# A change to a kernel

A Trainium2 kernel in raw Bass. Each change is traced through the code before it is run; then its result is given, and at the end why.

## The inputs

From the reference program:

~~~python
kernel_name = 'mk_early_fusion_d1_tok_img768_r4_62c36d'
~~~

The reference program's inputs, by name, type and shape:

~~~text
x: float32 [4, 32, 128, 128]
txt: float32 [4, 128, 192]
L0_tok_conv_w: float32 [128, 32, 8, 8]
L0_tok_conv_b: float32 [128]
L0_tok_ln1_g: float32 [2, 128]
L0_tok_ln1_b: float32 [2, 128]
L0_tok_qkv_w: float32 [2, 128, 1536]
L0_tok_out_w: float32 [2, 512, 128]
L0_tok_out_b: float32 [2, 128]
L0_tok_ln2_g: float32 [2, 128]
L0_tok_ln2_b: float32 [2, 128]
L0_tok_ff1_w: float32 [2, 128, 512]
L0_tok_ff1_b: float32 [2, 512]
L0_tok_ff2_w: float32 [2, 512, 128]
L0_tok_ff2_b: float32 [2, 128]
L0_tok_lnf_g: float32 [128]
L0_tok_lnf_b: float32 [128]
L0_tok_head_w: float32 [128, 192]
L0_tok_head_b: float32 [192]
L0_attn_g: float32 [512, 512]
L0_attn_attention_mask: float32 [1, 512]
L0_attn_Wq: float32 [192, 192]
L0_attn_bq: float32 [192]
L0_attn_Wv: float32 [192, 192]
L0_attn_bv: float32 [192]
L0_ffn_norm_scale: float32 [192]
L0_ffn_gate_w: float32 [16, 192]
L0_ffn_gate_b: float32 [16]
L0_ffn_mlp1_w: float32 [16, 768, 192]
L0_ffn_mlp1_b: float32 [16, 768]
L0_ffn_mlp2_w: float32 [16, 192, 384]
L0_ffn_mlp2_b: float32 [16, 192]
~~~

## The kernel

This version passes the check below. Parts that the changes do not touch are left out, as marked.

~~~python
import concourse.bass as bass
from concourse import mybir
from contextlib import ExitStack
import math
P = 128
NB, NPIX, D, KT = 4, 256, 128, 16
NT_IMG = NB * NPIX // P
LAYERS, INNER, HD, MLP = 2, 512, 64, 512
NPAIR = INNER // P
C, NH, DH = 192, 12, 16
NT = 12
KEYB = 12
QS = 1536
CB = C - P
QG = 4
QW = QS // QG
STK = 52
STKW = 68
ROW2 = 64
E, TOPK, FF = 16, 4, 384
BUCKET = QS + P
SPARE = E * BUCKET
MT = (TOPK * QS - E) // P + E
NSPARE = MT - TOPK * NT
COMB = C
TOKEN = C + E
RW = C + E + 1
DUMP = NT * P
LANE = [("conv", 0)]
# ... lines 30 to 32 left out
FIRST_LANE = LANE + [("S0", 0), ("S1", 0), ("S2", 0)]
TEXT_LANE = [("N", 0), ("PT", 0), ("PP", 0)]
def schedule():
    lanes = [(len(LANE) - 5 + i, TEXT_LANE, None, (6 * i + 2, 6 * i + 5)) for i in range(2)]
    lanes += [(b, LANE if b else FIRST_LANE, b, (3 * b, 3 * b + 1)) for b in range(NB)]
    return [(*lane[slot - start], b, tiles) for slot in range(len(LANE) + NB - 1)
            for start, lane, b, tiles in lanes if 0 <= slot - start < len(lane)]
NORMS = ("conv", "C", "D2", "H", "N")
ACC_JOBS = {"conv": 2, "A": 2, "K": 1, "C": 2, "D2": 2, "H": 2, "PP": 2}
ACT_JOBS = {"T": 1, "A": 2, "D1": 2, "PT": 1}
TOK_ACC = sum(ACC_JOBS.get(_s, 0) for _s, *_ in schedule())
def fusion_kernel(nc, patches, conv_w, cols, rows, qkv_w, out_w, ff1_w, ff2_w, head_w, txt,
                  wqv_a, wqv_b, gate_a, gate_b, nscale, w1_a, w1_b, w2, b2, out, xs):
    f32, f16, i32, u32 = mybir.dt.float32, mybir.dt.float16, mybir.dt.int32, mybir.dt.uint32
    ALU, ACT, AX = mybir.AluOpType, mybir.ActivationFunctionType, mybir.AxisListType
    ctx = ExitStack()
    with ctx:
        def sb(name, shape, dt=f32):
            return ctx.enter_context(nc.sbuf_tensor(name, shape, dt))
        def sem(name):
            return ctx.enter_context(nc.semaphore(name))
        ps = ctx.enter_context(nc.psum_tensor("ps", [P, 8 * 512], f32))
        def bank(i):
            return ps[:, i * 512:(i + 1) * 512]
        big = sb("big", [P, E * 2 * 768 + E * 3 * C])
        at = [0]
        def carve(n):
            at[0] += n
            return big[:, at[0] - n:at[0]]
# ... lines 62 to 77 left out
        mid = sb("mid", [P, 8448 + NH * STKW])
# ... lines 79 to 91 left out
        wqva_sb = mid[:, 6144:6528]
        wqvb_sb = mid[0:CB + 1, 6528:6912]
        hnT_both = mid[:, 6912:7424].rearrange("p (s n) -> p s n", s=2)
        hnT = [hnT_both[:, s, :] for s in range(2)]
        h_nrm = [mid[:, 7424 + 192 * i:7616 + 192 * i] for i in range(2)]
        rows_sb = mid[:, 7808:7808 + 5 * D]
        done_e = mid[0:1, 0:MT * E].rearrange("p (j e) -> p j e", j=MT)
        done_t = mid[0:1, MT * E:2 * MT * E].rearrange("p (j e) -> p j e", j=MT)
        over = mid[:, 2 * MT * E:2 * MT * E + E * NT].rearrange("p (e t) -> p e t", e=E)
        ej, sj, rowj, tmpj = [mid[0:1, 2304 + MT * i:2304 + MT * (i + 1)] for i in range(4)]
        combT = mid[0:E, 2560:2560 + NT * P]
        b2_sb = mid[0:E, 4096:4096 + C]
        iota_j = mid[0:1, 8448:8448 + MT]
        edges = mid[:, 8512:8512 + NT]
        xt = [mid[:, 6272 + i * RW:6272 + (i + 1) * RW] for i in range(2)]
        w_all = mid[:, 6720:6720 + MT]
        tok_all = mid[:, 6784:6784 + MT]
        tok_idx = [mid[:, 6848 + i:6849 + i].bitcast(u32) for i in range(2)]
        xtT = [mid[:, 384 + i * 256:640 + i * 256] for i in range(2)]
# ... lines 111 to 120 left out
        ident = sb("ident", [P, P])
        ident16 = sb("ident16", [P, P], f16)
        ones = sb("ones", [P, P])
        tri = sb("tri", [P, P])
        zero_rows = sb("zero_rows", [P, RW])
# ... lines 126 to 129 left out
        token_no = sb("token_no", [P, NT])
        bucket0 = sb("bucket0", [P, E])
# ... lines 132 to 140 left out
        cnt, tiles_e, ends = [qn[:, 16 * i:16 * i + 16] for i in range(3)]
# ... lines 142 to 152 left out
        ej_i, row_i = [o_nrm[0:1, MT * i:MT * (i + 1)].bitcast(i32) for i in range(2)]
        pad0_i = mid[0:1, 8528:8528 + E].bitcast(i32)
# ... lines 155 to 161 left out
        bank_mark = sb("bank_mark", [P, 1])
# ... lines 163 to 169 left out
        slot_e = sb("slot_e", [P, E])
        slot_oh = sb("slot_oh", [P, TOPK, E])
        comb_all = sb("comb_all", [P, NT, E])
# ... lines 173 to 198 left out
        stack_ready, tr_ready, tr_taken = sem("stack_ready"), sem("tr_ready"), sem("tr_taken")
# ... lines 200 to 202 left out
        onrm_ready, h_ready = sem("onrm_ready"), sem("h_ready")
        lmv_ready, lrstd_ready = sem("lmv_ready"), sem("lrstd_ready")
        ms_ready, rms_ready = sem("ms_ready"), sem("rms_ready")
        t_ready, mask_ready, slots_ready, rows_out = (sem("t_ready"), sem("mask_ready"), sem("slots_ready"),
                                                      sem("rows_out"))
        base_ready = sem("base_ready")
        plan_ready = sem("plan_ready")
        cnt_ready = sem("cnt_ready")
        pads_out = sem("pads_out")
        x_in, x_read = [sem("x_in0"), sem("x_in1")], sem("x_read")
        b2_in, xT_ones, x_copied = sem("b2_in"), sem("xT_ones"), sem("x_copied")
        xT_ready = sem("xT_ready")
        h_done, glu_ready, lin_ready, sig_ready = sem("h_done"), sem("glu_ready"), sem("lin_ready"), sem("sig_ready")
# ... lines 216 to 220 left out
        combT_psum, combT_ready = sem("combT_psum"), sem("combT_ready")
        bias_psum, bias_added = sem("bias_psum"), sem("bias_added")
        out_init, plan_consts = sem("out_init"), sem("plan_consts")
        NCONST = 18
        TR7 = 7
        def tr_base(r):
            return r * TR7 + 6
        def held_wait(eng, s, value):
            if not isinstance(value, int):
                value = eng.snap(value)
                eng.wait_ge(consts_ready, NCONST)
            eng.wait_ge(s, value)
        class Chain:
            def __init__(self, eng, s):
                self.eng, self.sem, self.base, self.n = eng, s, 0, 0
            def __call__(self, ins, held=False):
                self.n += 1
                ins.then_inc(self.sem, 1)
                (held_wait if held else type(self.eng).wait_ge)(self.eng, self.sem, self.base + self.n)
            def rebase(self, base):
                self.base, self.n = base, 0
        DVE_STEPS = 22
        POOL_STEPS = 2
        block = ctx.enter_context(nc.Block())
        @block.sync
        def _(sp):
# ... lines 247 to 250 left out
            for dst, src, s in ((rows_sb, rows[:, 0:5 * D].broadcast_to([P, 5 * D]), rows_in), (cols_sb[:], cols, cols_in),
# ... lines 252 to 255 left out
                                (headb_sb, rows[:, 5 * D:5 * D + C].broadcast_to([P, C]), headb_in)):
                sp.dma_start(dst, src).then_inc(s, 16)
            for dst, src in ((wqva_sb, wqv_a), (wqvb_sb, wqv_b), (gatea_sb[:], gate_a), (gateb_sb[:], gate_b),
                             (nscale_sb[:], nscale.broadcast_to([P, C]))):
                sp.dma_start(dst, src).then_inc(small_in, 16)
            for b in range(NB):
                sp.dma_start(h_res[:, 3 * b + 2, :], txt[b]).then_inc(small_in, 16)
            sp.wait_ge(acc_taken, TOK_ACC)
            for e in range(0, E, 4):
                sp.dma_start(w1a_sb[:, e * 768:(e + 4) * 768], w1_a[:, e * 768:(e + 4) * 768]).then_inc(w_in, 16)
                sp.dma_start(w1b_sb[0:CB + 1, e * 768:(e + 4) * 768], w1_b[:, e * 768:(e + 4) * 768]).then_inc(w_in, 16)
                sp.dma_start(w2_sb[:, e * 3 * C:(e + 4) * 3 * C], w2[:, e * 3 * C:(e + 4) * 3 * C]).then_inc(w_in, 16)
            sp.wait_ge(cnt_ready, 1)
            for e in range(E):
                first = sp.value_load(pad0_i[0:1, e:e + 1], min_val=0, max_val=SPARE - 2 * P)
                sp.dma_start(xs[bass.ds(first, 2 * P), :].rearrange("(t p) c -> p t c", p=P),
                             zero_rows[:].unsqueeze(1).broadcast_to([P, 2, RW])).then_inc(pads_out, 16)
            sp.wait_ge(probs_used, NT * KEYB)
            sp.dma_start(b2_sb, b2).then_inc(b2_in, 16)
            sp.wait_ge(rows_out, 16 * (TOPK * NT + 2))
            sp.wait_ge(plan_ready, 1)
            def load_rows(j, r, free=True):
                if free:
                    sp.wait_ge(x_read, j - 1)
                    sp.wait_ge(x_copied, j - 1)
                row = sp.value_load(row_i[0:1, bass.ds(j, 1)], min_val=0, max_val=SPARE + (NSPARE - 1) * P)
                sp.dma_start(xt[r], xs[bass.ds(row, P), :]).then_inc(x_in[r], 16)
            load_rows(0, 0, False)
            load_rows(1, 1, False)
# ... lines 285 to 289 left out
        def _(pool):
# ... lines 291 to 320 left out
            def ln_rstd(i, n):
                pool.wait_ge(mv_ready, i + 1)
                step(nc.gpsimd.tensor_scalar(vps[:, 0:n], mv[:, 0:n, 1], 1e-5, None, ALU.add))
                nc.gpsimd.tensor_tensor(rstd[:, 0:n], vps[:, 0:n], nhalf[:, 0:n], ALU.pow).then_inc(rstd_ready, 1)
            def norm_root(n):
                pool.wait_ge(ss_ready, n + 1)
                nc.gpsimd.tensor_tensor(nrm[:], ss[:], phalf[:, 0:NH], ALU.pow).then_inc(nrm_ready, 1)
# ... lines 328 to 359 left out
            def head_v(n, r):
                nc.gpsimd.tensor_copy(vhead[r][:, :, 0:DH], qv[:, :, bass.ds(n * DH + C, DH)]).then_inc(vhead_ready, 1)
            def route(r, par):
                pool.wait_ge(onrm_ready, r + 1)
                hr = h_res[:, bass.ds(r, 1), :].rearrange("p a c -> p (a c)")
                nc.gpsimd.tensor_tensor(hr, hr, o_nrm[:], ALU.add).then_inc(h_ready, 1)
            def route2(r, par):
                hr = h_res[:, bass.ds(r, 1), :].rearrange("p a c -> p (a c)")
                held_wait(pool, lmv_ready, r + 1)
                step(nc.gpsimd.tensor_scalar(vps[:, 0:1], mv[:, 0, 1:2], 1e-5, None, ALU.add))
                nc.gpsimd.tensor_tensor(rstd[:, 0:1], vps[:, 0:1], nhalf[:, 0:1], ALU.pow).then_inc(lrstd_ready, 1)
                held_wait(pool, ms_ready, r + 1)
                step(nc.gpsimd.tensor_scalar(mse[:], ms[:], 1.0 / C, 1e-5, ALU.mult, ALU.add))
                nc.gpsimd.tensor_tensor(rms[:], mse[:], nhalf[:, 0:1], ALU.pow).then_inc(rms_ready, 1)
                nc.gpsimd.tensor_tensor(hr, hr, ln[:], ALU.add).then_inc(base_ready, 1)
            def scatter(r, par):
                held_wait(pool, gd_ready, r + 1)
                nc.gpsimd.tensor_tensor(wexp[:], euler[:], gd[:], ALU.pow).then_inc(wexp_ready, 1)
                held_wait(pool, slots_ready, r + 1)
                for k in range(TOPK):
                    nc.gpsimd.indirect_dma_start(
                        xs[:, :], bass.IndirectOffsetOnAxis(ap=slot_u[:, k:k + 1], axis=0),
                        t_row[:], None).then_inc(rows_out, 16)
            def pool_head(n, r, par, first, last, prep2=True):
                if not first:
                    route(r, 1 - par)
                if not last:
                    if not first:
                        pool.wait_ge(oacc_ready, n)
                    head_v(n + 1, 1 - par)
                if not first:
                    route2(r, 1 - par)
                if not last and prep2:
                    norm_root(n + 2)
                if not first:
                    scatter(r, 1 - par)
# ... lines 396 to 401 left out
                    pool_head(i * 2 + (1 + p), i * 2 + p, 1 - p, False, False)
                    assert step.n == POOL_STEPS, step.n
            step.rebase(before + 8 * POOL_STEPS)
            pool_head(NT - 3, NT - 4, 1, False, False)
            pool_head(NT - 2, NT - 3, 0, False, False, prep2=False)
            pool.wait_ge(tr_taken, tr_base(NT - 2))
            nc.gpsimd.iota(iota_j, pattern=[[1, MT]], base=0, channel_multiplier=0,
                           allow_small_or_imprecise_dtypes=True).then_inc(plan_consts, 1)
            pool.wait_ge(plan_consts, 1)
            nc.gpsimd.iota(edges, pattern=[[P, NT]], base=0, channel_multiplier=0,
                           allow_small_or_imprecise_dtypes=True).then_inc(plan_consts, 1)
            pool_head(NT - 1, NT - 2, 1, False, True)
            route(NT - 1, 1)
            route2(NT - 1, 1)
            pool.wait_ge(pads_out, 16 * E)
            scatter(NT - 1, 1)
            def expert(j, r, added=None):
                if added is not None:
                    pool.wait_ge(y_out, added * 16)
                    pool.wait_ge(y_psum, added + 1)
                pool.wait_ge(sig_ready, j + 1)
                pool.wait_ge(prod_ready, j + 1)
                nc.gpsimd.tensor_tensor(actv[r], prod[r], sig[r], ALU.mult).then_inc(actv_ready, 1)
            def add_rows(j, r):
                held_wait(pool, y_ready2, j + 1)
                nc.gpsimd.indirect_dma_start(
                    out[:, :], bass.IndirectOffsetOnAxis(ap=tok_idx[r], axis=0), yt[r], None,
                    compute_op=ALU.add).then_inc(y_out, 16)
            expert(0, 0)
            expert(1, 1)
# ... lines 432 to 448 left out
        def _(pe):
            acc, acts, kts = [0], [0], [0]
            def acc_job():
                if acc[0] >= 2:
                    pe.wait_ge(acc_taken, acc[0] - 1)
                acc[0] += 1
                return bank((acc[0] - 1) % 2)
            def act_job():
                if acts[0] >= 2:
                    pe.wait_ge(act_taken, acts[0] - 1)
                acts[0] += 1
                return bank(2 + (acts[0] - 1) % 2)
            b7 = bank(7)
            b7h = bank(7).bitcast(f16)
            def stacks(g, n, job):
                if not isinstance(job, int) or job:
                    pe.wait_ge(tr_taken, job)
                if g == 0:
                    pe.wait_ge(stack_ready, n + 1)
                for s in range(8):
                    k = 8 * g + s
                    src = key_tok[:, k, :] if k < NH else qry_tok[:, k - NH, :]
                    last = nc.tensor.transpose(b7h[0:STKW, s * P:(s + 1) * P], src, ident16[:])
                last.then_inc(tr_ready, 1)
# ... lines 473 to 627 left out
            SETS = [ps[:, 0:QS], ps[:, QS:2 * QS]]
            oacc = bank(6)
            def scores(n_par, kb, s):
                if s is not None:
                    pe.wait_ge(probs_ready, s)
                for c, keys, qrys, row in ((0, keysT, qrysT, 0), (1, keysT2, qrysT2, ROW2), (2, keysT, qrysT, 0)):
                    last = nc.tensor.matmul(SETS[kb % 2][:, c * 512:(c + 1) * 512], keys[n_par][:, kb * P:(kb + 1) * P],
                                            qrys[n_par][:, c * 512:(c + 1) * 512], start=True, stop=True,
                                            tile_position=(row, 0))
                last.then_inc(scores_ready, 1)
            def weighted(n, par, kb):
                if kb == 0:
                    pe.wait_ge(vhead_ready, n + 1)
                    pe.wait_ge(oacc_ready, n)
                pe.wait_ge(probs_ready, n * KEYB + (kb + 1))
                for g in range(QG):
                    last = nc.tensor.matmul(oacc[32 * g:32 * g + 32, 0:QW], vhead[par][:, kb, :],
                                            probs[kb % 3][:, g * QW:(g + 1) * QW], start=(kb == 0),
                                            stop=(kb == KEYB - 1), tile_position=(0, 32 * g))
                last.then_inc(probs_used, 1)
            def out_transpose(r, job):
                pe.wait_ge(tr_taken, job)
                pe.wait_ge(oacc_ready, r + 1)
                for c in range(3):
                    last = nc.tensor.transpose(b7[:, c * P:(c + 1) * P], o_acc[:, c * P:(c + 1) * P], ident[:])
                last.then_inc(tr_ready, 1)
            def t_transpose(r, par, job):
                pe.wait_ge(tr_taken, job)
                pe.wait_ge(t_ready, r + 1)
                nc.tensor.transpose(b7[:, 0:P], t_row[:, 0:P], ident[:])
                nc.tensor.transpose(b7[0:CB, P:2 * P], t_row[:, P:C], ident[:]).then_inc(tr_ready, 1)
            def logits(job):
                pe.wait_ge(tr_taken, job)
                nc.tensor.matmul(b7[:, 0:E], tT[:, 0:P], gatea_sb[:], start=True, stop=False)
                nc.tensor.matmul(b7[:, 0:E], tT[0:CB + 1, P:2 * P], gateb_sb[:], start=False, stop=True).then_inc(tr_ready, 1)
            def ranks(r, job):
                pe.wait_ge(tr_taken, job)
                pe.wait_ge(mask_ready, r + 1)
                nc.tensor.matmul(b7[:, 0:E], tri[:], mask[:], start=True, stop=False)
                nc.tensor.matmul(b7[:, 0:E], ones[:], seen[:], start=False, stop=True).then_inc(tr_ready, 1)
            def counts(tiles, job):
                pe.wait_ge(tr_taken, job)
                pe.wait_ge(slots_ready, tiles)
                nc.tensor.matmul(b7[:, 0:E], ones[:], seen[:], start=True, stop=True).then_inc(tr_ready, 1)
            def pe_head(n, r, par, first, last):
                base = 3 if first else tr_base(r)
                for kb in range(KEYB):
                    if kb + 2 < KEYB:
                        scores(par, kb + 2, n * KEYB + (kb + 1))
                    elif not last:
                        if kb + 2 == KEYB:
                            pe.wait_ge(tr_taken, base + (3 if first else 4))
                        scores(1 - par, kb + 2 - KEYB, n * KEYB + (kb + 1))
                    weighted(n, par, kb)
                    if first:
                        if kb in (5, 7, 9):
                            stacks((kb - 5) // 2, n + 1, base + (kb - 5) // 2)
                    elif not last:
                        if kb == 1: out_transpose(r, base)
                        if kb == 2: stacks(0, n + 1, base + 1)
                        if kb == 4: stacks(1, n + 1, base + 2)
                        if kb == 5: stacks(2, n + 1, base + 3)
                        if kb == 7: t_transpose(r, 1 - par, base + 4)
                        if kb == 8: logits(base + 5)
                        if kb == 10: ranks(r, base + 6)
                    else:
                        if kb == 1: out_transpose(r, base)
                        if kb == 4: t_transpose(r, 1 - par, base + 1)
                        if kb == 5: logits(base + 2)
                        if kb == 6: ranks(r, base + 3)
                        if kb == 7: counts(NT - 1, base + 4)
            pe.wait_ge(acc_taken, TOK_ACC)
            pe.wait_ge(tr_taken, 3)
            scores(0, 0, None)
            scores(0, 1, None)
            pe_head(0, None, 0, True, False)
            with pe.Fori(0, 4) as i:
                for p in (0, 1):
                    pe_head(i * 2 + (1 + p), i * 2 + p, 1 - p, False, False)
            pe_head(NT - 3, NT - 4, 1, False, False)
            pe_head(NT - 2, NT - 3, 0, False, False)
            pe_head(NT - 1, NT - 2, 1, False, True)
            base = tr_base(NT - 2) + 5
            out_transpose(NT - 1, base)
            t_transpose(NT - 1, 1, base + 1)
            logits(base + 2)
            ranks(NT - 1, base + 3)
            counts(NT, base + 4)
            for t in range(NT):
                last = nc.tensor.transpose(ps[0:E, t * P:(t + 1) * P], comb_all[:, t, :], ident[:])
            last.then_inc(combT_psum, 1)
            pe.wait_ge(combT_ready, 1)
            pe.wait_ge(b2_in, 16)
            for t in range(NT):
                o = bank(t // 2)[:, (t % 2) * C:(t % 2) * C + C]
                nc.tensor.matmul(o, combT[:, t * P:(t + 1) * P], b2_sb, start=True, stop=True).then_inc(bias_psum, 1)
            pe.wait_ge(w_in, 16 * 12)
            pe.wait_ge(plan_ready, 1)
            pe.wait_ge(tr_taken, base + 5)
            pe.wait_ge(bias_added, NT // 2)
            def x_transpose(j, r, n_loaded):
                pe.wait_ge(x_in[r], n_loaded)
                o = bank(7 * r)
                nc.tensor.transpose(o[:, 0:P], xt[r][:, 0:P], ident[:])
                nc.tensor.transpose(o[0:CB, P:2 * P], xt[r][:, P:C], ident[:]).then_inc(x_read, 1)
            def mlp1(j, r, wait=True):
                ex = pe.value_load(ej_i[0:1, bass.ds(j, 1)], min_val=0, max_val=E - 1)
                pe.wait_ge(xT_ready, j + 1)
                if wait:
                    pe.wait_ge(lin_ready, j - 1)
                for half in range(2):
                    o = bank(1 + 2 * half + r)[:, 0:FF]
                    nc.tensor.matmul(o, xtT[r][:, 0:P], w1a_sb[:, bass.ds(ex * 768 + half * FF, FF)], start=True, stop=False)
                    nc.tensor.matmul(o, xtT[r][0:CB + 1, P:2 * P], w1b_sb[0:CB + 1, bass.ds(ex * 768 + half * FF, FF)],
                                     start=False, stop=True).then_inc(h_done, 1)
            def act_transpose(j, r, wait=True):
                pe.wait_ge(actv_ready, j + 1)
                if wait:
                    pe.wait_ge(aT_ready, j)
                for c in range(3):
                    last = nc.tensor.transpose(bank(5)[:, c * P:(c + 1) * P], actv[r][:, c * P:(c + 1) * P], ident[:])
                last.then_inc(aT_psum, 1)
            def mlp2(j, r, wait=True):
                ex = pe.value_load(ej_i[0:1, bass.ds(j, 1)], min_val=0, max_val=E - 1)
                pe.wait_ge(aT_ready, j + 1)
                if wait:
                    pe.wait_ge(y_sb, j)
                for c in range(3):
                    last = nc.tensor.matmul(bank(6)[:, 0:C], actT[r][:, c * P:(c + 1) * P],
                                            w2_sb[:, bass.ds((ex * 3 + c) * C, C)], start=(c == 0), stop=(c == 2))
                last.then_inc(y_psum, 1)
# ... lines 759 to 797 left out
        def _(act):
            acts = [0]
            def act_job():
                acts[0] += 1
                act.wait_ge(act_ready, acts[0])
                return bank(2 + (acts[0] - 1) % 2)
            act.wait_ge(cols_in, 16)
            kts, trks, acc, half = 0, 0, 0, {}
            for stage, l, b, tiles in schedule():
# ... lines 807 to 841 left out
                if stage == "PT":
                    src = act_job().rearrange("p (s n) -> p s n", s=2)
                    nc.scalar.activation(hnT_both[:, :, 0:P], src[:, :, 0:P], ACT.Identity)
                    nc.scalar.activation(hnT_both[0:CB, :, P:2 * P], src[0:CB, :, P:2 * P], ACT.Identity).then_inc(act_taken, 1)
                acc += ACC_JOBS.get(stage, 0)
            SETS = [ps[:, 0:QS], ps[:, QS:2 * QS]]
            def act_head(n):
                for kb in range(KEYB):
                    act.wait_ge(scores_ready, n * KEYB + (kb + 1))
                    if not isinstance(n, int) or n * KEYB + kb >= 3:
                        act.wait_ge(probs_used, n * KEYB + kb - 2)
                    nc.scalar.activation(probs[kb % 3], SETS[kb % 2], ACT.Exp, scale=0.5).then_inc(probs_ready, 1)
                    if kb == 0 and not (isinstance(n, int) and n == 0):
                        sums_copy(n)
            def sums_copy(n):
                act.wait_ge(probs_used, n * KEYB)
                nc.scalar.activation(o_acc[:], bank(6)[:, 0:QW], ACT.Identity).then_inc(oacc_ready, 1)
            act_head(0)
            with act.Fori(1, NT) as i:
                act_head(i)
            sums_copy(NT)
            act.wait_ge(combT_psum, 1)
            nc.scalar.activation(combT, ps[0:E, 0:NT * P], ACT.Identity).then_inc(combT_ready, 1)
            act.wait_ge(plan_ready, 1)
            def x_copy(j, r):
                ex = act.value_load(ej_i[0:1, bass.ds(j, 1)], min_val=0, max_val=E - 1)
                act.wait_ge(x_read, j + 1)
                o = bank(7 * r)
                nc.scalar.activation(xtT[r][:, 0:P], o[:, 0:P], ACT.Identity)
                nc.scalar.activation(xtT[r][0:CB, P:2 * P], o[0:CB, P:2 * P], ACT.Identity).then_inc(xT_ready, 1)
                nc.scalar.activation(w_all[:, bass.ds(j, 1)], xt[r][:, bass.ds(ex + COMB, 1)], ACT.Identity)
                nc.scalar.activation(tok_all[:, bass.ds(j, 1)], xt[r][:, TOKEN:RW].bitcast(u32),
                                     ACT.Identity).then_inc(x_copied, 1)
            def sigmoid(j, r):
                act.wait_ge(glu_ready, j + 1)
                nc.scalar.activation(sig[r], glu[r], ACT.Sigmoid, scale=1.702).then_inc(sig_ready, 1)
            def y_tile(j, r, wait=True):
                act.wait_ge(y_psum, j + 1)
                if wait:
                    act.wait_ge(y_out, j * 16 - 16)
                act.wait_ge(x_copied, j + 1)
                nc.scalar.activation(yt[r], bank(6)[:, 0:C], ACT.Identity, scale=w_all[:, bass.ds(j, 1)]).then_inc(y_sb, 1)
                nc.scalar.activation(tok_idx[r], tok_all[:, bass.ds(j, 1)], ACT.Identity).then_inc(y_ready2, 1)
# ... lines 885 to 915 left out
        def _(dve):
            step = Chain(dve, dve_step)
            acc, lns = [0], [0]
            def acc_job():
                acc[0] += 1
                dve.wait_ge(acc_ready, acc[0])
                return bank((acc[0] - 1) % 2)
# ... lines 923 to 935 left out
            def image_norm(b):
                layer_norm([x_res[:, 2 * b + s, :] for s in range(2)], [x_nrm[:, 2 * b + s, :] for s in range(2)])
            b7 = bank(7)
            b7h = bank(7).bitcast(f16)
            def heads(ap):
                return ap.rearrange("p (h d) -> p h d", h=NH)
            def per_head(ap):
                return ap.unsqueeze(2).broadcast_to([P, NH, DH])
            def prep_squares(n):
                qh = qv[:, bass.ds(n, 1), 0:C].rearrange("p a c -> p (a c)")
                step(nc.vector.tensor_tensor(sq[:], qh, qh, ALU.mult))
                nc.vector.reduce_sum(ss[:], heads(sq[:]), AX.X).then_inc(ss_ready, 1)
# ... lines 948 to 967 left out
                def heads_of(t, order):
                    return t[par].rearrange(order, h=NH)
# ... lines 970 to 1073 left out
            def output(r, job):
                dve.wait_ge(tr_ready, job + 1)
                src = b7[:, 0:QW].rearrange("p (c g d) -> p c g d", c=3, g=QG)
                step(nc.vector.reciprocal(o_rec[:].unsqueeze(3), src[:, :, :, 16:17]))
                dst = o_nrm[:].rearrange("p (g c d) -> p c g d", g=QG, c=3)
                nc.vector.tensor_tensor(dst, src[:, :, :, 0:DH], o_rec[:].unsqueeze(3).broadcast_to([P, 3, QG, DH]),
                                        ALU.mult).then_inc(onrm_ready, 1)
                nc.vector.tensor_copy(bank_mark[:], ones[:, 0:1]).then_inc(tr_taken, 1)
            def norm_stats(r, par):
                hr = h_res[:, bass.ds(r, 1), :].rearrange("p a c -> p (a c)")
                dve.wait_ge(h_ready, r + 1)
                step(nc.vector.bn_stats(stat[:, 0, :], hr))
                nc.vector.memset(bank_mark[:], 0.0)
                nc.vector.bn_aggr(mv[:, 0, :], stat[:, 0, :]).then_inc(lmv_ready, 1)
            def norm_square(r, par):
                hr = h_res[:, bass.ds(r, 1), :].rearrange("p a c -> p (a c)")
                dve.wait_ge(lrstd_ready, r + 1)
                dve.wait_ge(lmv_ready, r + 1)
                step(nc.vector.tensor_scalar(ln[:], hr, mv[:, 0, 0:1], rstd[:, 0:1], ALU.subtract, ALU.mult))
                step(nc.vector.tensor_tensor(sq[:], ln[:], ln[:], ALU.mult))
                nc.vector.reduce_sum(ms[:], sq[:], AX.X).then_inc(ms_ready, 1)
            def norm_rows(r, par):
                dve.wait_ge(rms_ready, r + 1)
                dve.wait_ge(rows_out, r * (16 * TOPK) + 32)
                nc.vector.scalar_tensor_tensor(t_row[:, 0:C], ln[:], rms[:], nscale_sb[:], ALU.mult,
                                               ALU.mult).then_inc(t_ready, 1)
                nc.vector.tensor_copy(t_row[:, TOKEN:RW].bitcast(u32), token_no[:, bass.ds(r, 1)])
            def tT_copy(job):
                dve.wait_ge(tr_ready, job + 1)
                nc.vector.tensor_copy(tT[:, 0:P], b7[:, 0:P])
                nc.vector.tensor_copy(tT[0:CB, P:2 * P], b7[0:CB, P:2 * P]).then_inc(tr_taken, 1)
            def choose(r, job):
                dve.wait_ge(tr_ready, job + 1)
                nc.vector.tensor_copy(logit[:], b7[:, 0:E]).then_inc(tr_taken, 1)
                held_wait(dve, tr_taken, job + 1)
                step(nc.vector.max(top8[:], logit[:]))
                nc.vector.tensor_scalar(gd[:], top8[:, 0:TOPK], top8[:, 0:1], None, ALU.subtract).then_inc(gd_ready, 1)
                step(nc.vector.max_index(top_i[:], top8[:], logit[:]))
                step(nc.vector.tensor_copy(top_f[:], top_i[:, 0:TOPK]))
                step(nc.vector.tensor_tensor(onehot[:], iota_e[:].unsqueeze(1).broadcast_to([P, TOPK, E]),
                                             top_f[:].unsqueeze(2).broadcast_to([P, TOPK, E]), ALU.is_equal))
                nc.vector.reduce_sum(mask[:], onehot[:].rearrange("p k e -> p e k"), AX.X).then_inc(mask_ready, 1)
            def place(r, par, job):
                dve.wait_ge(tr_ready, job + 1)
                nc.vector.tensor_tensor(slot_e[:], b7[:, 0:E], bucket0[:], ALU.add).then_inc(tr_taken, 1)
                dve.wait_ge(tr_taken, job + 1)
                step(nc.vector.tensor_tensor(slot_oh[:], onehot[:], slot_e[:].unsqueeze(1).broadcast_to([P, TOPK, E]), ALU.mult))
                step(nc.vector.tensor_tensor(seen[:], seen[:], mask[:], ALU.add))
                step(nc.vector.reduce_sum(slot_f[:], slot_oh[:], AX.X))
                nc.vector.tensor_copy(slot_u[:], slot_f[:]).then_inc(slots_ready, 1)
            def weigh(r):
                comb = comb_all[:, bass.ds(r, 1), :].rearrange("p a e -> p (a e)")
                dve.wait_ge(wexp_ready, r + 1)
                nc.vector.tensor_tensor(slot_oh[:], onehot[:], wexp[:].unsqueeze(2).broadcast_to([P, TOPK, E]), ALU.mult)
                step(nc.vector.reduce_sum(wsum[:], wexp[:], AX.X))
                nc.vector.reduce_sum(slot_e[:], slot_oh[:].rearrange("p k e -> p e k"), AX.X)
                step(nc.vector.reciprocal(wrec[:], wsum[:]))
                nc.vector.tensor_scalar(t_row[:, COMB:TOKEN], slot_e[:], wrec[:], None, ALU.mult)
                step(nc.vector.tensor_scalar(comb, slot_e[:], wrec[:], None, ALU.mult))
            def dve_head(n, r, par, first, last, prep2=True):
                base = 3 if first else tr_base(r)
                if not first:
                    output(r, base)
                if first:
                    for g in range(3):
                        stack_copy(g, 1 - par, base + g)
                elif not last:
                    stack_copy(0, 1 - par, base + 1)
                    norm_stats(r, 1 - par)
                    stack_copy(1, 1 - par, base + 2)
                    norm_square(r, 1 - par)
                    stack_copy(2, 1 - par, base + 3)
                    norm_rows(r, 1 - par)
                    if prep2:
                        prep_squares(n + 2)
                    tT_copy(base + 4)
                    choose(r, base + 5)
                    weigh(r)
                    place(r, 1 - par, base + 6)
                else:
                    norm_stats(r, 1 - par)
                    norm_square(r, 1 - par)
                    norm_rows(r, 1 - par)
                    tT_copy(base + 1)
                    choose(r, base + 2)
                    weigh(r)
                    place(r, 1 - par, base + 3)
                    dve.wait_ge(slots_ready, NT - 1)
                    dve.wait_ge(tr_ready, base + 5)
                    nc.vector.tensor_tensor(slot_e[:], b7[:, 0:E], bucket0[:], ALU.add).then_inc(tr_taken, 1)
                    dve.wait_ge(tr_taken, base + 5)
                    nc.vector.tensor_copy(pad0_i, slot_e[0:1, :]).then_inc(cnt_ready, 1)
                if first:
                    prep_squares(n + 2)
                if not last and prep2:
                    prep(n + 2)
            dve_head(0, None, 0, True, False)
            before = step.n
# ... lines 1172 to 1187 left out
            weigh(NT - 1)
            place(NT - 1, 1, base + 3)
            dve.wait_ge(slots_ready, NT)
            dve.wait_ge(tr_ready, base + 5)
            nc.vector.tensor_copy(cnt, b7[:, 0:E]).then_inc(tr_taken, 1)
            dve.wait_ge(tr_taken, base + 5)
            dve.wait_ge(plan_consts, 2)
            step(nc.vector.tensor_tensor(over, cnt.unsqueeze(2).broadcast_to([P, E, NT]),
                                         edges.unsqueeze(1).broadcast_to([P, E, NT]), ALU.is_gt))
            step(nc.vector.reduce_sum(tiles_e, over, AX.X))
            step(nc.vector.tensor_tensor_scan(ends, ones[:, 0:E], tiles_e, 0.0, ALU.mult, ALU.add))
            step(nc.vector.tensor_tensor(done_e, ends[0:1, :].unsqueeze(1).broadcast_to([1, MT, E]),
                                         iota_j.unsqueeze(2).broadcast_to([1, MT, E]), ALU.is_le))
            step(nc.vector.reduce_sum(ej, done_e, AX.X))
            step(nc.vector.tensor_tensor(done_t, done_e, tiles_e[0:1, :].unsqueeze(1).broadcast_to([1, MT, E]), ALU.mult))
            step(nc.vector.reduce_sum(sj, done_t, AX.X))
            step(nc.vector.tensor_tensor(tmpj, iota_j, sj, ALU.subtract))
            step(nc.vector.tensor_scalar(rowj, ej, float(BUCKET), None, ALU.mult))
            step(nc.vector.scalar_tensor_tensor(row_i, tmpj, float(P), rowj, ALU.mult, ALU.add))
            nc.vector.tensor_scalar(ej_i, ej, float(E - 1), None, ALU.min).then_inc(plan_ready, 1)
            dve.wait_ge(base_ready, NT)
            for t in range(0, NT, 2):
                dve.wait_ge(bias_psum, t + 2)
                pair = h_res[:, t:t + 2, :].rearrange("p t c -> p (t c)")
                nc.vector.tensor_tensor(pair, pair, bank(t // 2)[:, 0:2 * C], ALU.add).then_inc(bias_added, 1)
            for r in range(2):
                nc.vector.memset(xtT[r][CB:CB + 1, P:2 * P], 1.0).then_inc(xT_ones, 1)
            def clip(j, r):
                dve.wait_ge(h_done, j * 2 + 1)
                if not isinstance(j, int) or j >= 2:
                    dve.wait_ge(actv_ready, j - 1)
                nc.vector.tensor_scalar(glu[r], bank(1 + r)[:, 0:FF], 7.0, None, ALU.min).then_inc(glu_ready, 1)
                dve.wait_ge(h_done, j * 2 + 2)
                nc.vector.tensor_scalar(lin[r], bank(3 + r)[:, 0:FF], -7.0, 7.0, ALU.max, ALU.min).then_inc(lin_ready, 1)
                dve.wait_ge(lin_ready, j + 1)
                nc.vector.scalar_tensor_tensor(prod[r], lin[r], 1.0, glu[r], ALU.add, ALU.mult).then_inc(prod_ready, 1)
            def actT_copy(j, r):
                dve.wait_ge(aT_psum, j + 1)
                nc.vector.tensor_copy(actT[r], bank(5)[:, 0:FF]).then_inc(aT_ready, 1)
# ... lines 1227 to 1241 left out
def kernel(**inputs):
# ... lines 1243 to 1248 left out
    def fold(w, k):
        return cc(np.moveaxis(w.reshape((k, 128) + w.shape[1:]), 0, 1))
# ... lines 1251 to 1280 left out
    args = [nc.dram_tensor(n, v.shape, mybir.dt.from_np(v.dtype), kind="ExternalInput").ap() for n, v in arrays.items()]
    f32 = mybir.dt.float32
    out = nc.dram_tensor("out", (DUMP + P, C), f32, kind="ExternalOutput").ap()
    xs = nc.dram_tensor("expert_in", (SPARE + NSPARE * P, RW), f32, kind="Internal").ap()
# ... lines 1285 to 1288 left out
~~~

## The check

Each version is built for the chip and then run in the instruction-level simulator with its race detector on. The run must end, and the outputs must be finite and agree with the reference within bounds. A version can fail by a data race, a semaphore race, a deadlock, NaN or inf, wrong values, a read of memory that it has not written, or a refusal by the build. The simulator fills memory that was never written with NaN and refuses most reads of bytes that still belong to an earlier tile.

## Change 1, to the kernel above

~~~diff
--- before.py
+++ after.py
@@ -19,6 +19,7 @@
 ROW2 = 64
 E, TOPK, FF = 16, 4, 384
 BUCKET = QS + P
+BIAS_BANK = (3, 4, 5, 0, 1, 2)
 SPARE = E * BUCKET
 MT = (TOPK * QS - E) // P + E
 NSPARE = MT - TOPK * NT
@@ -95,13 +96,12 @@
         hnT = [hnT_both[:, s, :] for s in range(2)]
         h_nrm = [mid[:, 7424 + 192 * i:7616 + 192 * i] for i in range(2)]
         rows_sb = mid[:, 7808:7808 + 5 * D]
-        done_e = mid[0:1, 0:MT * E].rearrange("p (j e) -> p j e", j=MT)
-        done_t = mid[0:1, MT * E:2 * MT * E].rearrange("p (j e) -> p j e", j=MT)
-        over = mid[:, 2 * MT * E:2 * MT * E + E * NT].rearrange("p (e t) -> p e t", e=E)
-        ej, sj, rowj, tmpj = [mid[0:1, 2304 + MT * i:2304 + MT * (i + 1)] for i in range(4)]
+        done_e, done_t = [mid[:, E * i:E * (i + 1)] for i in range(2)]
+        over = mid[:, 128:128 + E * NT].rearrange("p (e t) -> p e t", e=E)
+        ej, sj, rowj, tmpj = [mid[:, 64 + i:65 + i] for i in range(4)]
+        plan_cols = mid[:, 72:74]
         combT = mid[0:E, 2560:2560 + NT * P]
         b2_sb = mid[0:E, 4096:4096 + C]
-        iota_j = mid[0:1, 8448:8448 + MT]
         edges = mid[:, 8512:8512 + NT]
         xt = [mid[:, 6272 + i * RW:6272 + (i + 1) * RW] for i in range(2)]
         w_all = mid[:, 6720:6720 + MT]
@@ -206,7 +206,7 @@
         t_ready, mask_ready, slots_ready, rows_out = (sem("t_ready"), sem("mask_ready"), sem("slots_ready"),
                                                       sem("rows_out"))
         base_ready = sem("base_ready")
-        plan_ready = sem("plan_ready")
+        plan_cols_ready, plan_ready = sem("plan_cols_ready"), sem("plan_ready")
         cnt_ready = sem("cnt_ready")
         pads_out = sem("pads_out")
         x_in, x_read = [sem("x_in0"), sem("x_in1")], sem("x_read")
@@ -267,9 +267,9 @@
                 sp.dma_start(w2_sb[:, e * 3 * C:(e + 4) * 3 * C], w2[:, e * 3 * C:(e + 4) * 3 * C]).then_inc(w_in, 16)
             sp.wait_ge(cnt_ready, 1)
             for e in range(E):
-                first = sp.value_load(pad0_i[0:1, e:e + 1], min_val=0, max_val=SPARE - 2 * P)
-                sp.dma_start(xs[bass.ds(first, 2 * P), :].rearrange("(t p) c -> p t c", p=P),
-                             zero_rows[:].unsqueeze(1).broadcast_to([P, 2, RW])).then_inc(pads_out, 16)
+                first = sp.value_load(pad0_i[0:1, e:e + 1], min_val=0, max_val=SPARE - 3 * P)
+                sp.dma_start(xs[bass.ds(first, 3 * P), :].rearrange("(t p) c -> p t c", p=P),
+                             zero_rows[:].unsqueeze(1).broadcast_to([P, 3, RW])).then_inc(pads_out, 16)
             sp.wait_ge(probs_used, NT * KEYB)
             sp.dma_start(b2_sb, b2).then_inc(b2_in, 16)
             sp.wait_ge(rows_out, 16 * (TOPK * NT + 2))
@@ -375,6 +375,8 @@
             def scatter(r, par):
                 held_wait(pool, gd_ready, r + 1)
                 nc.gpsimd.tensor_tensor(wexp[:], euler[:], gd[:], ALU.pow).then_inc(wexp_ready, 1)
+                if isinstance(r, int) and r >= NT - 2:
+                    pool.wait_ge(pads_out, 16 * E)
                 held_wait(pool, slots_ready, r + 1)
                 for k in range(TOPK):
                     nc.gpsimd.indirect_dma_start(
@@ -405,15 +407,11 @@
             pool_head(NT - 3, NT - 4, 1, False, False)
             pool_head(NT - 2, NT - 3, 0, False, False, prep2=False)
             pool.wait_ge(tr_taken, tr_base(NT - 2))
-            nc.gpsimd.iota(iota_j, pattern=[[1, MT]], base=0, channel_multiplier=0,
-                           allow_small_or_imprecise_dtypes=True).then_inc(plan_consts, 1)
-            pool.wait_ge(plan_consts, 1)
             nc.gpsimd.iota(edges, pattern=[[P, NT]], base=0, channel_multiplier=0,
                            allow_small_or_imprecise_dtypes=True).then_inc(plan_consts, 1)
             pool_head(NT - 1, NT - 2, 1, False, True)
             route(NT - 1, 1)
             route2(NT - 1, 1)
-            pool.wait_ge(pads_out, 16 * E)
             scatter(NT - 1, 1)
             def expert(j, r, added=None):
                 if added is not None:
@@ -669,8 +667,8 @@
                 pe.wait_ge(tr_taken, job)
                 pe.wait_ge(slots_ready, tiles)
                 nc.tensor.matmul(b7[:, 0:E], ones[:], seen[:], start=True, stop=True).then_inc(tr_ready, 1)
-            def pe_head(n, r, par, first, last):
-                base = 3 if first else tr_base(r)
+            def pe_head(n, r, par, first, last, count=False):
+                base = 3 if first else tr_base(r) + last
                 for kb in range(KEYB):
                     if kb + 2 < KEYB:
                         scores(par, kb + 2, n * KEYB + (kb + 1))
@@ -690,12 +688,12 @@
                         if kb == 7: t_transpose(r, 1 - par, base + 4)
                         if kb == 8: logits(base + 5)
                         if kb == 10: ranks(r, base + 6)
+                        if kb == 11 and count: counts(n, base + 7)
                     else:
                         if kb == 1: out_transpose(r, base)
                         if kb == 4: t_transpose(r, 1 - par, base + 1)
                         if kb == 5: logits(base + 2)
                         if kb == 6: ranks(r, base + 3)
-                        if kb == 7: counts(NT - 1, base + 4)
             pe.wait_ge(acc_taken, TOK_ACC)
             pe.wait_ge(tr_taken, 3)
             scores(0, 0, None)
@@ -705,25 +703,39 @@
                 for p in (0, 1):
                     pe_head(i * 2 + (1 + p), i * 2 + p, 1 - p, False, False)
             pe_head(NT - 3, NT - 4, 1, False, False)
-            pe_head(NT - 2, NT - 3, 0, False, False)
+            pe_head(NT - 2, NT - 3, 0, False, False, count=True)
             pe_head(NT - 1, NT - 2, 1, False, True)
             base = tr_base(NT - 2) + 5
             out_transpose(NT - 1, base)
+            for t in range(NT - 1):
+                last = nc.tensor.transpose(ps[0:E, t * P:(t + 1) * P], comb_all[:, t, :], ident[:])
+            last.then_inc(combT_psum, 1)
             t_transpose(NT - 1, 1, base + 1)
             logits(base + 2)
             ranks(NT - 1, base + 3)
             counts(NT, base + 4)
-            for t in range(NT):
-                last = nc.tensor.transpose(ps[0:E, t * P:(t + 1) * P], comb_all[:, t, :], ident[:])
-            last.then_inc(combT_psum, 1)
+            nc.tensor.transpose(ps[0:E, (NT - 1) * P:NT * P], comb_all[:, NT - 1, :], ident[:]).then_inc(combT_psum, 1)
+            def weighted_bias(pair):
+                if pair == 3:
+                    pe.wait_ge(combT_ready, 2)
+                for s in range(2):
+                    t = 2 * pair + s
+                    last = nc.tensor.matmul(bank(BIAS_BANK[pair])[:, s * C:s * C + C], combT[:, t * P:(t + 1) * P], b2_sb,
+                                            start=True, stop=True)
+                last.then_inc(bias_psum, 1)
             pe.wait_ge(combT_ready, 1)
             pe.wait_ge(b2_in, 16)
-            for t in range(NT):
-                o = bank(t // 2)[:, (t % 2) * C:(t % 2) * C + C]
-                nc.tensor.matmul(o, combT[:, t * P:(t + 1) * P], b2_sb, start=True, stop=True).then_inc(bias_psum, 1)
+            weighted_bias(0)
+            pe.wait_ge(tr_taken, base + 5)
+            pe.wait_ge(plan_cols_ready, 1)
+            for c in range(2):
+                last = nc.tensor.matmul(b7[0:1, c * P:(c + 1) * P], plan_cols[:, c:c + 1], ident[:], start=True, stop=True)
+            last.then_inc(tr_ready, 1)
+            for pair in range(1, NT // 2):
+                weighted_bias(pair)
             pe.wait_ge(w_in, 16 * 12)
             pe.wait_ge(plan_ready, 1)
-            pe.wait_ge(tr_taken, base + 5)
+            pe.wait_ge(tr_taken, base + 6)
             pe.wait_ge(bias_added, NT // 2)
             def x_transpose(j, r, n_loaded):
                 pe.wait_ge(x_in[r], n_loaded)
@@ -860,8 +872,9 @@
             with act.Fori(1, NT) as i:
                 act_head(i)
             sums_copy(NT)
-            act.wait_ge(combT_psum, 1)
-            nc.scalar.activation(combT, ps[0:E, 0:NT * P], ACT.Identity).then_inc(combT_ready, 1)
+            for i, cols_ in enumerate((slice(0, (NT - 1) * P), slice((NT - 1) * P, NT * P))):
+                act.wait_ge(combT_psum, i + 1)
+                nc.scalar.activation(combT[:, cols_], ps[0:E, cols_], ACT.Identity).then_inc(combT_ready, 1)
             act.wait_ge(plan_ready, 1)
             def x_copy(j, r):
                 ex = act.value_load(ej_i[0:1, bass.ds(j, 1)], min_val=0, max_val=E - 1)
@@ -1131,7 +1144,7 @@
                 nc.vector.tensor_scalar(t_row[:, COMB:TOKEN], slot_e[:], wrec[:], None, ALU.mult)
                 step(nc.vector.tensor_scalar(comb, slot_e[:], wrec[:], None, ALU.mult))
             def dve_head(n, r, par, first, last, prep2=True):
-                base = 3 if first else tr_base(r)
+                base = 3 if first else tr_base(r) + last
                 if not first:
                     output(r, base)
                 if first:
@@ -1150,6 +1163,12 @@
                     choose(r, base + 5)
                     weigh(r)
                     place(r, 1 - par, base + 6)
+                    if not prep2:
+                        dve.wait_ge(slots_ready, NT - 2)
+                        dve.wait_ge(tr_ready, base + 8)
+                        nc.vector.tensor_tensor(slot_e[:], b7[:, 0:E], bucket0[:], ALU.add).then_inc(tr_taken, 1)
+                        dve.wait_ge(tr_taken, base + 8)
+                        nc.vector.tensor_copy(pad0_i, slot_e[0:1, :]).then_inc(cnt_ready, 1)
                 else:
                     norm_stats(r, 1 - par)
                     norm_square(r, 1 - par)
@@ -1158,11 +1177,6 @@
                     choose(r, base + 2)
                     weigh(r)
                     place(r, 1 - par, base + 3)
-                    dve.wait_ge(slots_ready, NT - 1)
-                    dve.wait_ge(tr_ready, base + 5)
-                    nc.vector.tensor_tensor(slot_e[:], b7[:, 0:E], bucket0[:], ALU.add).then_inc(tr_taken, 1)
-                    dve.wait_ge(tr_taken, base + 5)
-                    nc.vector.tensor_copy(pad0_i, slot_e[0:1, :]).then_inc(cnt_ready, 1)
                 if first:
                     prep_squares(n + 2)
                 if not last and prep2:
@@ -1191,25 +1205,30 @@
             dve.wait_ge(tr_ready, base + 5)
             nc.vector.tensor_copy(cnt, b7[:, 0:E]).then_inc(tr_taken, 1)
             dve.wait_ge(tr_taken, base + 5)
-            dve.wait_ge(plan_consts, 2)
+            dve.wait_ge(plan_consts, 1)
             step(nc.vector.tensor_tensor(over, cnt.unsqueeze(2).broadcast_to([P, E, NT]),
                                          edges.unsqueeze(1).broadcast_to([P, E, NT]), ALU.is_gt))
             step(nc.vector.reduce_sum(tiles_e, over, AX.X))
             step(nc.vector.tensor_tensor_scan(ends, ones[:, 0:E], tiles_e, 0.0, ALU.mult, ALU.add))
-            step(nc.vector.tensor_tensor(done_e, ends[0:1, :].unsqueeze(1).broadcast_to([1, MT, E]),
-                                         iota_j.unsqueeze(2).broadcast_to([1, MT, E]), ALU.is_le))
+            step(nc.vector.tensor_scalar(done_e, ends, token_no[:, 0:1], None, ALU.is_le))
             step(nc.vector.reduce_sum(ej, done_e, AX.X))
-            step(nc.vector.tensor_tensor(done_t, done_e, tiles_e[0:1, :].unsqueeze(1).broadcast_to([1, MT, E]), ALU.mult))
+            step(nc.vector.tensor_tensor(done_t, done_e, tiles_e, ALU.mult))
             step(nc.vector.reduce_sum(sj, done_t, AX.X))
-            step(nc.vector.tensor_tensor(tmpj, iota_j, sj, ALU.subtract))
+            step(nc.vector.tensor_tensor(tmpj, token_no[:, 0:1], sj, ALU.subtract))
             step(nc.vector.tensor_scalar(rowj, ej, float(BUCKET), None, ALU.mult))
-            step(nc.vector.scalar_tensor_tensor(row_i, tmpj, float(P), rowj, ALU.mult, ALU.add))
-            nc.vector.tensor_scalar(ej_i, ej, float(E - 1), None, ALU.min).then_inc(plan_ready, 1)
+            nc.vector.tensor_scalar(plan_cols[:, 0:1], ej, float(E - 1), None, ALU.min)
+            nc.vector.scalar_tensor_tensor(plan_cols[:, 1:2], tmpj, float(P), rowj, ALU.mult,
+                                           ALU.add).then_inc(plan_cols_ready, 1)
+            dve.wait_ge(tr_ready, base + 6)
+            nc.vector.tensor_copy(ej_i, b7[0:1, 0:MT])
+            nc.vector.tensor_copy(row_i, b7[0:1, P:P + MT]).then_inc(tr_taken, 1)
+            dve.wait_ge(tr_taken, base + 6)
+            nc.vector.tensor_copy(bank_mark[:], ones[:, 0:1]).then_inc(plan_ready, 1)
             dve.wait_ge(base_ready, NT)
             for t in range(0, NT, 2):
-                dve.wait_ge(bias_psum, t + 2)
+                dve.wait_ge(bias_psum, t // 2 + 1)
                 pair = h_res[:, t:t + 2, :].rearrange("p t c -> p (t c)")
-                nc.vector.tensor_tensor(pair, pair, bank(t // 2)[:, 0:2 * C], ALU.add).then_inc(bias_added, 1)
+                nc.vector.tensor_tensor(pair, pair, bank(BIAS_BANK[t // 2])[:, 0:2 * C], ALU.add).then_inc(bias_added, 1)
             for r in range(2):
                 nc.vector.memset(xtT[r][CB:CB + 1, P:2 * P], 1.0).then_inc(xT_ones, 1)
             def clip(j, r):
~~~

### Trace

1. Hunks in order.
 - `BIAS_BANK = (3, 4, 5, 0, 1, 2)` is new.
 - The plan scratch moves to one tile per partition at `mid` columns 0:32, 64:68, 72:74 and 128:320; `iota_j` goes.
 - `plan_cols_ready` is new.
 - SP pads become 3*P rows.
 - `scatter` gains a `pads_out` wait for r >= 10; the later one is removed.
 - Pool loses one iota.
 - `counts` moves to head 10 on PE, with `+ last` on the base.
 - The PE tail splits the `comb_all` transposes 11 + 1, regroups bias matmuls and adds two plan matmuls into bank 7.
 - ACT copies `combT` in two slices.
 - DVE moves the pad block to head 10 and rewrites plan and bias reads.

2. Constants: MT = 6128 // 128 + 16 = 63, BUCKET = 1664, SPARE = 26624. `first` for expert 15 after ten tiles is at most 24960 + 1280 = 26240 = SPARE - 384. Tiles 10 and 11 add at most 256 rows and rounding adds 127, so 383 rows need zeros and 384 are written. Each pad ends at most at 1280 + 384 = 1664, inside its bucket.

3. Are late scatters ordered after the pads? Tiles 0 to 9 hold rows below `first`. `scatter(10)` and `scatter(11)` meet `pool.wait_ge(pads_out, 16 * E)`. The `r` values there are Python integers, so the branch is live. `load_rows` waits for all `rows_out`, and the last of those follow the pads.

4. Can that wait deadlock? Pool's r = 10 scatter issues `wexp_ready` before the pads wait. SP's pads need `cnt_ready`, which DVE gives in head 10 after `place(9)`. `place(9)` needs `wexp_ready` 10, from `scatter(9)`, which has no pads wait. `counts(10, 76)` needs `tr_taken` 76 and `slots_ready` 10, both from `place(9)`. No cycle.

5. Transpose job numbers. Head 10 has base tr_base(9) = 69: output 69, stacks 70 to 72, t 73, logits 74, ranks 75, counts 76. DVE waits `tr_ready` 77 and then `tr_taken` 77. Head 11 has 76 + 1 = 77: jobs 77 to 80. The tail base is 76 + 5 = 81: out 81, t 82, logits 83, ranks 84, counts 85, plan 86. The plan matmuls wait `tr_taken` 86; DVE waits `tr_ready` 87. `x_transpose` is gated at `tr_taken` 87. All counts meet.

6. Is `slot_e` or `pad0_i` clobbered? In `place(9)` the reader of `slot_e` is a waited step. The block rewrites `slot_e`, waits 77, then copies to `mid` 8528:8544. Stack transposes for head 11 were taken by 73, and `edges` ends at 8524. `seen` is next written in `place(10)`, behind ranks job 80, later on PE than counts.

7. Plan operands. `token_no[:, 0:1]` supplies the tile number, one per partition; its fill lies in left-out lines, but its use as token number makes column 0 the partition index. `cnt`, `tiles_e` and `ends` are valid on 128 partitions because `ones` broadcasts counts. `plan_cols[:, c:c+1]` as a [128,1] stationary against `ident` gives one row of 128 in bank 7. DVE copies it to i32. Column 0 is written before column 1, whose completion increments `plan_cols_ready` on a strict FIFO engine. Columns 63 to 127 are ignored. `over` ends at 320, below `xtT` at 384.

8. Bias: bank 3 is written after `combT_ready` 1; ACT's last Exp reads precede that on ACT's queue. Pairs 0 to 2 use combT tiles 0 to 5, in the first slice. Pairs 3 to 5 in banks 0 to 2 wait `combT_ready` 2. DVE waits `t // 2 + 1`, one increment per pair, with the same bank map. Closed.

9. Early `comb_all` transposes: tile 10 comes from `weigh(10)`, a waited step before `place(10)` increments `tr_taken` to 81. `out_transpose(11, 81)` waits for that and for `oacc_ready` 12. The set-0 reads by ACT are over. Inputs are ordered.

10. Are the split transposes ordered against ACT's copy? The first group writes columns 0 to 1407: banks 0, 1 and bank 2 from 1024 to 1407. At `combT_psum` 1, ACT reads `ps[0:E, 0:1408]`, including bank 2 on partitions 0 to 15. The last transpose writes columns 1408 to 1535, also bank 2, the same quadrant. The bytes differ, but the bank is one.

11. What makes PE wait for that ACT read? Between the groups PE runs `t_transpose(11, ...)` (`tr_taken` 82, `t_ready` 12), logits (83), ranks (84, `mask_ready` 12), counts (85, `slots_ready` 12). Those come from DVE. DVE in turn waits for Pool (`h_ready`, `lrstd_ready`, `rms_ready`, `wexp_ready`) and for `rows_out`. Pool waits for DVE and `pads_out`. ACT's last signal in that chain is `oacc_ready` 12, before the copy. `combT_ready` is first awaited by PE after the last transpose. No printed edge orders the copy before the write.

12. How serious is it? The Trainium skill's PSUM page says a TensorE write and a ScalarE read in the same bank and quadrant collide even at disjoint columns, with an error and wrong data, and says to guard by bank. Here the long normalisation and routing chain makes actual simultaneity improbable, since ACT's copy of 1408 columns takes little over a microsecond. A detector working by order per bank would report it; one working by bytes or elapsed time would not.

13. Other exposure: the first `combT` slice is now written to `mid` 2560:3968 before tile 11 is normalised. The attention operands are spent by `oacc_ready` 12; some occupants of `mid` are in left-out lines, so nothing further rests on it.

14. Forecast: arithmetic, counts and pads hold. The one unclosed place is bank 2, read by ACT and written by PE with no ordering edge. A bank conflict reported as a race is the likeliest failure, though elapsed time could hide it.

Verdict before the run: it fails with a data race (chance of passing: 50 in 100).

### Result

The version failed with a data race.

~~~text
PsumBankConflict: PSUM bank conflict (core 0): PE WRITE(ps) and the earlier Activation READ(ps) both use PSUM bank 2, partitions 0-31, and nothing orders them: the earlier instruction is Activation instruction #301 and engine PE is only synchronized with Activation instructions through #300.
Prior Instruction I-4292 : ACT Activation wait:S[combT_psum]>=1 out=[dt.float32@mid_set+2560:[[9264, 16], [1, 1408]]] in=[dt.float32@ps_set:[[4096, 16], [1, 1408]], 0, 1, 0] func=ActivationFunctionType.Identity  update:S[combT_ready]++1
Current Instruction I-3049 :  PE Matmult out=[dt.float32@ps_set+1408:[[4096, 16], [1, 128]]] in=[dt.float32@ident_set:[[128, 128], [1, 128]], dt.float32@comb_all_set+176:[[192, 128], [1, 16]]] start_tensor_calc=True stop_tensor_calc=True is_transpose=True tile_size=(128, 32) tile_position=(0, 0)  update:S[combT_psum]++1
~~~

## Trying a fix

Steps 10 and 11 found this fault. The prior side, I-4292, is ACT instruction #301, the copy of 1408 columns. The current side, I-3049, is PE's transpose of tile 11 at column 1408, also bank 2, partitions 0-31. PE is synchronized only through #300. It must await the copy's `combT_ready` 1 before writing.

~~~diff
--- before.py
+++ after.py
@@ -715,4 +715,5 @@
             ranks(NT - 1, base + 3)
             counts(NT, base + 4)
+            pe.wait_ge(combT_ready, 1)
             nc.tensor.transpose(ps[0:E, (NT - 1) * P:NT * P], comb_all[:, NT - 1, :], ident[:]).then_inc(combT_psum, 1)
             def weighted_bias(pair):
~~~

ACT's first copy needs only `combT_psum` 1, so the new wait closes no cycle, and both copies keep their counts. The second copy follows the last transpose; pairs 3 to 5, which reuse banks 0 to 2, already await `combT_ready` 2. The tail's job numbers still meet at 87. What remains is a fault hidden behind this one, such as a left-out occupant of `mid` under the early `combT` slice or the new plan matmuls. Chance of passing: 86 in 100.

The patched version passed the check.

The run confirms that `pe.wait_ge(combT_ready, 1)` before the last transpose orders the bank 2 accesses in the simulator; the patched version was not run on a chip. The patch cures the fault and gives up only an overlap of that transpose with ACT's first copy. Another way would be to split after tile 7, at column 1024, in PE's groups and in ACT's slices, which keeps the groups in separate banks. The later wait for the same value is now redundant.

## Why change 1 failed

The deciding rule is order per PSUM bank and quadrant: a TensorE write and a ScalarE read there need an ordering edge even where their bytes differ. The Trainium skill's PSUM page gives the reason, a collision if both run at once, so on the chip the harm needs the two to coincide. Before the change all twelve transposes preceded the single `combT_psum` increment, and the next writes to those banks came after `pe.wait_ge(combT_ready, 1)`.

The trace in hindsight. Steps 10 and 11 decided it and hold. The doubt in step 12, whether the check works by order per bank or by bytes or elapsed time, is settled: it reports missing order on a bank with disjoint columns. Step 7 relied on left-out lines for the fill of `token_no`, and step 13 left other occupants of `mid` open. The patched version passes with both unchanged, which settles them for the simulator only.

To carry over. When a batch of PE writes to PSUM is split so that another engine reads the first part early, check whether the split falls inside a bank. If it does, and both parts touch the same quadrant of 32 partitions, look for a wait that orders that read before the next write to that bank and quadrant.
